# Attention output stage: placement of the gated tiles in SBUF, its order relative to the attention core, and renamed or re-wrapped declarations

A Trainium2 kernel in raw Bass, reviewed for correctness before it was run.

## The reference

~~~python
import numpy as np
import jax
import jax.numpy as jnp
def _softmax(x, axis=-1):
    return jax.nn.softmax(x, axis=axis)
def _gelu(x):
    return jax.nn.gelu(x, approximate=True)
def _silu(x):
    return jax.nn.silu(x)
def _sigmoid(x):
    return jax.nn.sigmoid(x)
def _layernorm(x, axis=-1, eps=1e-05):
    m = jnp.mean(x, axis=axis, keepdims=True)
    v = jnp.var(x, axis=axis, keepdims=True)
    return (x - m) / jnp.sqrt(v + eps)
def _scatter_add(tgt, idx, src, axis=0):
    return tgt.at[idx].add(src)
def _segment_sum(src, seg, n):
    return jax.ops.segment_sum(src, seg, n)
kernel_name = 'mk_macaron_d1_jaxref_r4_e4f333'
def setup_inputs(seed: int=0):
    np.random.seed(seed)
    _w = jnp.asarray
    def _L0_attn_setup():
        import jax, jax.numpy as jnp
        import numpy as np
        from jax import lax
        B, L, D = (2, 1024, 512)
        K, KQ, M, H = (32, 4, 8, 8)
        MEM = K * H
        FLAT = K * H * M
        CONV_W = 4
        DIM_SWIGLU = H * 3 * 2
        N_DECAY = K - 4
        def _forward(x, W_mem, conv_k, W_q, theta, decay_slopes, anchor_slopes, score_scale, W_re, W_im, norm_scale, W_out):
            b, l, d = x.shape
            z = x @ W_mem
            z = lax.conv_general_dilated(z, conv_k, window_strides=(1,), padding=[(CONV_W - 1, 0)], dimension_numbers=('NHC', 'HIO', 'NHC'), feature_group_count=MEM + K)
            k_val = z[..., :MEM].reshape(b, l, K, H)
            s_raw = z[..., MEM:].reshape(b, l, K, 1)
            q = (x @ W_q).reshape(b, l, KQ, H, M, 2)
            q_re, q_im = (q[..., 0], q[..., 1])
            pos = jnp.arange(l, dtype=jnp.float32)
            slopes_d = jax.nn.softplus(decay_slopes).reshape(1, 1, -1, 1)
            slopes_a = jax.nn.softplus(anchor_slopes).reshape(1, 1, -1, 1)
            dist = jnp.maximum(jnp.float32(l - 1) - pos, 0.0)
            log_w = jnp.concatenate([-slopes_d * dist[None, :, None, None], -slopes_a * pos[None, :, None, None]], axis=2)
            log_p = jnp.clip(score_scale[None, None, :, None] * s_raw, -20.0, 20.0)
            p_w = jnp.exp(log_p + log_w)
            phi = k_val[..., None] * theta
            re_k, im_k = (jnp.cos(phi), jnp.sin(phi))
            pw5 = p_w[..., None]
            merged = jnp.concatenate([p_w.squeeze(-1), (pw5 * re_k).reshape(b, l, FLAT), (pw5 * im_k).reshape(b, l, FLAT)], axis=-1)
            cs = jnp.cumsum(merged, axis=1)
            den = cs[..., :K]
            num_re = cs[..., K:K + FLAT]
            num_im = cs[..., K + FLAT:]
            inv_den = 1.0 / jnp.maximum(den[..., None], 0.0001)
            state_re = num_re.reshape(b, l, K, H, M) * inv_den[..., None]
            state_im = num_im.reshape(b, l, K, H, M) * inv_den[..., None]
            n_rep = K // KQ
            q_re = jnp.repeat(q_re, n_rep, axis=2)
            q_im = jnp.repeat(q_im, n_rep, axis=2)
            out_re = jnp.sum(state_re * q_re + state_im * q_im, axis=-1)
            out_im = jnp.sum(state_im * q_re - state_re * q_im, axis=-1)
            out_re = out_re * norm_scale
            out_im = out_im * norm_scale
            y = jnp.einsum('blkh,khn->blkn', out_re, W_re) + jnp.einsum('blkh,khn->blkn', out_im, W_im)
            y_val, y_gate = jnp.split(y, 2, axis=-1)
            y = (y_val * jax.nn.silu(y_gate)).reshape(b, l, -1)
            return y @ W_out
        key = jax.random.key(seed)
        ks = jax.random.split(key, 8)
        x = jax.random.normal(ks[0], (B, L, D), dtype=jnp.float32)
        W_mem = jax.random.normal(ks[1], (D, MEM + K), dtype=jnp.float32) / np.sqrt(D)
        conv_k = jax.random.normal(ks[2], (CONV_W, 1, MEM + K), dtype=jnp.float32) * 0.3
        W_q = jax.random.normal(ks[3], (D, KQ * H * M * 2), dtype=jnp.float32) / np.sqrt(D)
        theta = jnp.asarray(np.tile(np.geomspace(0.001, 3.0, M).reshape(1, 1, 1, 1, M), (1, 1, K, H, 1)), dtype=jnp.float32)
        decay_slopes = jnp.asarray(np.log(np.expm1(np.geomspace(0.001, 0.1, N_DECAY))), dtype=jnp.float32)
        anchor_slopes = jnp.asarray(np.log(np.expm1(np.geomspace(0.01, 0.1, 4))), dtype=jnp.float32)
        score_scale = jnp.ones((K,), dtype=jnp.float32)
        g = np.sqrt(2.0 / (H + DIM_SWIGLU))
        W_re = jax.random.normal(ks[4], (K, H, DIM_SWIGLU), dtype=jnp.float32) * g
        W_im = jax.random.normal(ks[5], (K, H, DIM_SWIGLU), dtype=jnp.float32) * g
        norm_scale = jnp.ones((1, 1, K, H), dtype=jnp.float32)
        W_out = jax.random.normal(ks[6], (K * H * 3, D), dtype=jnp.float32) / np.sqrt(K * H * 3)
        return {'x': x, 'W_mem': W_mem, 'conv_k': conv_k, 'W_q': W_q, 'theta': theta, 'decay_slopes': decay_slopes, 'anchor_slopes': anchor_slopes, 'score_scale': score_scale, 'W_re': W_re, 'W_im': W_im, 'norm_scale': norm_scale, 'W_out': W_out}
    _L0_attn_in = _L0_attn_setup()
    def _L0_ffn_setup():
        import jax, jax.numpy as jnp
        import numpy as np
        K = 2
        def gelu(v):
            return jax.nn.gelu(v, approximate=False)
        key = jax.random.key(seed)
        ks = jax.random.split(key, 10)
        B, S, D, H, E = (4, 512, 512, 256, 8)
        SH = 2 * H
        u = lambda k_, shape, b: jax.random.uniform(k_, shape, jnp.float32, -b, b)
        return {'x': jax.random.normal(ks[0], (B, S, D), jnp.float32), 'gate_w': u(ks[1], (D, E), 1.0 / D), 'w1': u(ks[2], (E, D, H), 1.0 / D), 'b1': u(ks[3], (E, H), 1.0 / np.sqrt(D)), 'w2': u(ks[4], (E, H, D), 1.0 / H), 'b2': u(ks[5], (E, D), 1.0 / np.sqrt(H)), 'shared_w1': u(ks[6], (D, SH), 1.0 / D), 'shared_b1': u(ks[7], (SH,), 1.0 / np.sqrt(D)), 'shared_w2': u(ks[8], (SH, D), 1.0 / SH), 'shared_b2': u(ks[9], (D,), 1.0 / np.sqrt(SH))}
    _L0_ffn_in = _L0_ffn_setup()
    _d = {'L0_attn_x': _L0_attn_in['x'], 'L0_attn_W_mem': _L0_attn_in['W_mem'], 'L0_attn_conv_k': _L0_attn_in['conv_k'], 'L0_attn_W_q': _L0_attn_in['W_q'], 'L0_attn_theta': _L0_attn_in['theta'], 'L0_attn_decay_slopes': _L0_attn_in['decay_slopes'], 'L0_attn_anchor_slopes': _L0_attn_in['anchor_slopes'], 'L0_attn_score_scale': _L0_attn_in['score_scale'], 'L0_attn_W_re': _L0_attn_in['W_re'], 'L0_attn_W_im': _L0_attn_in['W_im'], 'L0_attn_norm_scale': _L0_attn_in['norm_scale'], 'L0_attn_W_out': _L0_attn_in['W_out'], 'L0_ffn_gate_w': _L0_ffn_in['gate_w'], 'L0_ffn_w1': _L0_ffn_in['w1'], 'L0_ffn_b1': _L0_ffn_in['b1'], 'L0_ffn_w2': _L0_ffn_in['w2'], 'L0_ffn_b2': _L0_ffn_in['b2'], 'L0_ffn_shared_w1': _L0_ffn_in['shared_w1'], 'L0_ffn_shared_b1': _L0_ffn_in['shared_b1'], 'L0_ffn_shared_w2': _L0_ffn_in['shared_w2'], 'L0_ffn_shared_b2': _L0_ffn_in['shared_b2']}
    _x0 = _d['L0_attn_x']
    _d['L0_attn_x'] = jax.random.normal(jax.random.fold_in(jax.random.key(seed), 1), (4, 512, 512), dtype=_x0.dtype)
    del _x0
    return _d
def reference(L0_attn_x, L0_attn_W_mem, L0_attn_conv_k, L0_attn_W_q, L0_attn_theta, L0_attn_decay_slopes, L0_attn_anchor_slopes, L0_attn_score_scale, L0_attn_W_re, L0_attn_W_im, L0_attn_norm_scale, L0_attn_W_out, L0_ffn_gate_w, L0_ffn_w1, L0_ffn_b1, L0_ffn_w2, L0_ffn_b2, L0_ffn_shared_w1, L0_ffn_shared_b1, L0_ffn_shared_w2, L0_ffn_shared_b2):
    def _L0_attn_ref(x, W_mem, conv_k, W_q, theta, decay_slopes, anchor_slopes, score_scale, W_re, W_im, norm_scale, W_out):
        import jax, jax.numpy as jnp
        import numpy as np
        from jax import lax
        B, L, D = (2, 1024, 512)
        K, KQ, M, H = (32, 4, 8, 8)
        MEM = K * H
        FLAT = K * H * M
        CONV_W = 4
        DIM_SWIGLU = H * 3 * 2
        N_DECAY = K - 4
        def _forward(x, W_mem, conv_k, W_q, theta, decay_slopes, anchor_slopes, score_scale, W_re, W_im, norm_scale, W_out):
            b, l, d = x.shape
            z = x @ W_mem
            z = lax.conv_general_dilated(z, conv_k, window_strides=(1,), padding=[(CONV_W - 1, 0)], dimension_numbers=('NHC', 'HIO', 'NHC'), feature_group_count=MEM + K)
            k_val = z[..., :MEM].reshape(b, l, K, H)
            s_raw = z[..., MEM:].reshape(b, l, K, 1)
            q = (x @ W_q).reshape(b, l, KQ, H, M, 2)
            q_re, q_im = (q[..., 0], q[..., 1])
            pos = jnp.arange(l, dtype=jnp.float32)
            slopes_d = jax.nn.softplus(decay_slopes).reshape(1, 1, -1, 1)
            slopes_a = jax.nn.softplus(anchor_slopes).reshape(1, 1, -1, 1)
            dist = jnp.maximum(jnp.float32(l - 1) - pos, 0.0)
            log_w = jnp.concatenate([-slopes_d * dist[None, :, None, None], -slopes_a * pos[None, :, None, None]], axis=2)
            log_p = jnp.clip(score_scale[None, None, :, None] * s_raw, -20.0, 20.0)
            p_w = jnp.exp(log_p + log_w)
            phi = k_val[..., None] * theta
            re_k, im_k = (jnp.cos(phi), jnp.sin(phi))
            pw5 = p_w[..., None]
            merged = jnp.concatenate([p_w.squeeze(-1), (pw5 * re_k).reshape(b, l, FLAT), (pw5 * im_k).reshape(b, l, FLAT)], axis=-1)
            cs = jnp.cumsum(merged, axis=1)
            den = cs[..., :K]
            num_re = cs[..., K:K + FLAT]
            num_im = cs[..., K + FLAT:]
            inv_den = 1.0 / jnp.maximum(den[..., None], 0.0001)
            state_re = num_re.reshape(b, l, K, H, M) * inv_den[..., None]
            state_im = num_im.reshape(b, l, K, H, M) * inv_den[..., None]
            n_rep = K // KQ
            q_re = jnp.repeat(q_re, n_rep, axis=2)
            q_im = jnp.repeat(q_im, n_rep, axis=2)
            out_re = jnp.sum(state_re * q_re + state_im * q_im, axis=-1)
            out_im = jnp.sum(state_im * q_re - state_re * q_im, axis=-1)
            out_re = out_re * norm_scale
            out_im = out_im * norm_scale
            y = jnp.einsum('blkh,khn->blkn', out_re, W_re) + jnp.einsum('blkh,khn->blkn', out_im, W_im)
            y_val, y_gate = jnp.split(y, 2, axis=-1)
            y = (y_val * jax.nn.silu(y_gate)).reshape(b, l, -1)
            return y @ W_out
        return _forward(x, W_mem, conv_k, W_q, theta, decay_slopes, anchor_slopes, score_scale, W_re, W_im, norm_scale, W_out)
    def _L0_ffn_ref(x, gate_w, w1, b1, w2, b2, shared_w1, shared_b1, shared_w2, shared_b2):
        import jax, jax.numpy as jnp
        import numpy as np
        K = 2
        def gelu(v):
            return jax.nn.gelu(v, approximate=False)
        B, S, D = x.shape
        E = gate_w.shape[1]
        xf = x.reshape(-1, D)
        logits = xf @ gate_w
        top_logits, top_idx = jax.lax.top_k(logits, K)
        top_gates = jax.nn.softmax(top_logits, axis=-1)
        gates = jnp.sum(jax.nn.one_hot(top_idx, E, dtype=xf.dtype) * top_gates[..., None], axis=1)
        h = gelu(jnp.einsum('nd,edh->neh', xf, w1) + b1)
        out_e = jnp.einsum('neh,ehd->ned', h, w2) + b2
        routed = jnp.einsum('ne,ned->nd', gates, out_e)
        shared = gelu(xf @ shared_w1 + shared_b1) @ shared_w2 + shared_b2
        return (routed + shared).reshape(B, S, D)
    x = L0_attn_x
    x = x + 0.5 * _L0_ffn_ref(_layernorm(x, axis=-1), L0_ffn_gate_w, L0_ffn_w1, L0_ffn_b1, L0_ffn_w2, L0_ffn_b2, L0_ffn_shared_w1, L0_ffn_shared_b1, L0_ffn_shared_w2, L0_ffn_shared_b2)
    x = x + _L0_attn_ref(_layernorm(x, axis=-1), L0_attn_W_mem, L0_attn_conv_k, L0_attn_W_q, L0_attn_theta, L0_attn_decay_slopes, L0_attn_anchor_slopes, L0_attn_score_scale, L0_attn_W_re, L0_attn_W_im, L0_attn_norm_scale, L0_attn_W_out)
    x = x + 0.5 * _L0_ffn_ref(_layernorm(x, axis=-1), L0_ffn_gate_w, L0_ffn_w1, L0_ffn_b1, L0_ffn_w2, L0_ffn_b2, L0_ffn_shared_w1, L0_ffn_shared_b1, L0_ffn_shared_w2, L0_ffn_shared_b2)
    return x
_drawn_inputs = setup_inputs
def setup_inputs(seed=0):
    import zlib
    import numpy as np
    out = dict(_drawn_inputs(seed))
    spreads = {'L0_attn_score_scale': (1.0, 0.6), 'L0_attn_norm_scale': (1.0, 0.2)}
    factors = {'L0_ffn_gate_w': 3.769,
     'L0_ffn_w1': 29.089,
     'L0_ffn_b1': 29.73,
     'L0_ffn_w2': 8.0,
     'L0_ffn_b2': 3.142,
     'L0_ffn_shared_w1': 29.065,
     'L0_ffn_shared_b1': 28.931,
     'L0_ffn_shared_w2': 8.0,
     'L0_ffn_shared_b2': 2.953}
    for name, (base, spread) in spreads.items():
        noise = np.random.default_rng([zlib.crc32(name.encode()), seed]).standard_normal(out[name].shape)
        drawn = base * np.exp(spread * noise) if base else spread * noise
        out[name] = jnp.asarray(drawn.astype(out[name].dtype))
    for name, factor in factors.items():
        out[name] = (out[name] * factor).astype(out[name].dtype)
    return out
~~~

## The kernel before

This version passed the check below.

Parts that the change does not touch are left out, as marked.

~~~python
import math
from contextlib import ExitStack
import numpy as np
import concourse.bass as bass
from concourse import mybir
from concourse.alu_op_type import AluOpType as ALU
F32 = mybir.dt.float32
F32R = mybir.dt.float32r
I32 = mybir.dt.int32
ACT = mybir.ActivationFunctionType
AX = mybir.AxisListType
P = 128
TWO_PI = 6.283185
class Line:
    def __init__(self, sem):
        self.sem, self.value = sem, 0
    def mark(self, instruction, by=1):
        instruction.then_inc(self.sem, by)
        self.value += by
        return (self, self.value)
class Readers(dict):
    def __init__(self):
# ... lines 23 to 38 left out
def macaron(nc, x, w_mem, conv_k, w_q, theta, decay, anchor, score_scale, w_re, w_im, norm_scale,
            w_out, gate_w, w1, b1, w2, b2, sw1, sb1, sw2, sb2, out):
    B, T, D = x.shape
    E, _, H = w1.shape
    SH = sw1.shape[1]
    K, HH, N2 = w_re.shape
    M = theta.shape[4]
    KQ = w_q.shape[1] // (HH * M * 2)
    CW = conv_k.shape[0]
    KH = K * HH
    KC = D // P
    TB = T // P
    HALVES = KH // P
    EC = H // P
    SC = SH // P
    NV = N2 // 2
    VT = K * NV // P
    ND = decay.shape[0]
    KT = P // HH
    QUARTERS = 2 * HALVES
    QV = KT // 2 * NV
    VH = VT // HALVES
    KPQ = K // KQ
    QH = KQ // HALVES
    assert (P, T, D) == (128, 512, 512) and HH * M * 2 == P and K == 32 and CW == 4 and 2 * QV == 3 * P
    ctx = ExitStack()
    with ctx:
        def sb(name, shape, dt=F32):
            return ctx.enter_context(nc.sbuf_tensor(name, shape, dt))
        def line(name):
            return Line(ctx.enter_context(nc.semaphore(name)))
        NW = 2
        w1_ring = sb("w1_ring", [P, NW, 2, KC, H], F32R)
        w2_ring = sb("w2_ring", [P, NW, 2, EC, D], F32R)
        sw1_sb = sb("sw1_sb", [P, 2, KC, SH], F32R)
        sw2_sb = sb("sw2_sb", [P, 2, SC, D], F32R)
        gate_sb = sb("gate_sb", [P, KC, 2, E], F32R)
        gate_raw = sb("gate_raw", [P, KC, E])
        bias_sb = sb("bias_sb", [P, E * EC + SC])
        wmem_sb = sb("wmem_sb", [P, KC, KH + K])
        wq_sb = sb("wq_sb", [P, KC, KQ, 2, M, HH])
        wbd_sb = sb("wbd_sb", [P, QUARTERS, 2, 2 * P])
        wout_sb = sb("wout_sb", [P, VT, D])
        conv_sb = sb("conv_sb", [P, HALVES + 1, CW])
        theta_sb = sb("theta_sb", [P, HALVES, M])
        norm_sb = sb("norm_sb", [P, HALVES])
        scale_sb = sb("scale_sb", [K, 1])
        G0 = 2 * K
        logw_sb = sb("logw_sb", [K, T])
        BR = 3 * (E + 1)
        bias_parts = sb("bias_parts", [BR, 2, T], F32R)
        b2_sb = bias_parts[:, 0, :]
        ident = sb("ident", [P, P])
        rep_sb = sb("rep_sb", [K, KH])
        before = sb("before", [P, E, E])
        minus_half = sb("minus_half", [P, TB])
        half_pi = sb("half_pi", [P, 1])
        zero1 = sb("zero1", [P, 1])
        slope = sb("slope", [K, 8])
        xin = sb("xin", [P, TB, D])
        norms = {user: (sb(f"stats_{user}", [P, TB, 6]), sb(f"mv_{user}", [P, TB, 2]),
                        sb(f"rstd_{user}", [P, 3, TB])) for user in ("ffn", "attn")}
        xnT = sb("xnT", [P, 2, KC, T], F32R)
        NHB = 3
        hT = sb("hT", [P, NHB, T])
        NHP = 2
        hparts = sb("hparts", [P, NHP, 2, T], F32R)
        NGB = 2
        gateT = sb("gateT", [P, NGB, T])
        lg = sb("lg", [P, TB, E])
        cmp_a = sb("cmp_a", [P, TB, E, E])
        cmp_b = sb("cmp_b", [P, TB, E, E])
        rank = sb("rank", [P, TB, E])
        top = sb("top", [P, TB])
        ge = sb("ge", [P, TB, E])
        GC = G0 // 2
        gcols = sb("gcols", [P, TB, GC + E])
        NRES = TB
        res = sb("res", [P, NRES, D])
        kval = sb("kval", [P, HALVES, T])
        pwx = sb("pwx", [P, HALVES, T])
        high_rows = sb("high_rows", [P, 2, T])
        pw = high_rows[0:K, :, :]
        gT = bias_parts[:, 1, :]
        gate_rows = high_rows[G0 + GC:G0 + GC + E, 0, :]
        logitsT = high_rows[G0:G0 + 2 * E, 1, :]
        outT = sb("outT", [P, HALVES, 2, T])
        NQX = 2
        qx = sb("qx", [P, NQX, 2, T])
        core = sb("core", [P, 20 * 256])
        turn = core[:, 0:2 * T].rearrange("p (s t) -> p s t", s=2)
        trig = core[:, 2 * T:6 * T].rearrange("p (s c t) -> p s c t", s=2, c=2)
        run = core[:, 6 * T:8 * T].rearrange("p (c t) -> p c t", c=2)
        prod = core[:, 8 * T:10 * T].rearrange("p (c t) -> p c t", c=2)
        anT = core[:, 2 * T:6 * T].rearrange("p (c t) -> p c t", c=KC)
        ZP = T + CW - 1
        zT = core[:, 6 * T:6 * T + 2 * 516].rearrange("p (s t) -> p s t", s=2)
        qT = outT[:, 1, :, :]
        yT = [kval[:, 0, :], pwx[:, 0, :], outT[:, 0, 0, :]] + [core[:, v * T:(v + 1) * T] for v in range(VH)]
        acc = ctx.enter_context(nc.psum_tensor("acc", [P, TB, D], F32))
        hps = ctx.enter_context(nc.psum_tensor("hps", [P, 2, T], F32))
        misc = ctx.enter_context(nc.psum_tensor("misc", [P, 2, T], F32))
        x1_dram = nc.dram_tensor("x1_rows", (B, T, D), F32).ap()
        x2_dram = nc.dram_tensor("x2_rows", (B, T, D), F32).ap()
        q_dram = nc.dram_tensor("q_cols", (KQ, M, HH, 2, T), F32)
        g_dram = nc.dram_tensor("gate_cols", (E, T), F32)
        w1_dram = nc.dram_tensor("w1_parts", (E, P, 2, KC, H), F32).ap()
        w2_dram = nc.dram_tensor("w2_parts", (E, P, 2, EC, D), F32).ap()
        w_dram = (w1_dram, w2_dram)
        pe, act, dve, pool = line("s_pe"), line("s_act"), line("s_dve"), line("s_pool")
        row_buffers = {"xin": xin, "res": res}
        l_res = [line(f"s_res{i}") for i in range(NRES)]
        l_rows = {"xin": [line(f"s_xin{i}") for i in range(TB)], "res": l_res}
        l_gst = line("s_gate_store")
        l_gate = [line(f"s_gate{i}") for i in range(NGB)]
        l_qst = [line(f"s_q_store{i}") for i in range(2)]
        l_qx = [line(f"s_qx{i}") for i in range(NQX)]
        l_out = [line(f"s_out_half{i}") for i in range(HALVES)]
        l_const = line("s_const")
        l_b2 = line("s_b2_low")
        l_shared = [line(f"s_shared_w{i}") for i in (1, 2)]
        l_attn = line("s_attn_weights")
        l_raw = [[line(f"s_raw{i}_{n}") for n in range(NW)] for i in (1, 2)]
        l_w = [[line(f"s_w{i}_{n}") for n in range(NW)] for i in (1, 2)]
        lines = [pe, act, dve, pool, *l_rows["xin"], *l_res, l_gst, *l_gate, *l_qst, *l_qx, *l_out, l_const, l_b2,
                 *l_shared,
                 l_attn, *l_raw[0], *l_raw[1], *l_w[0], *l_w[1]]
        PARTS = ((0, 0), (0, 1), (1, 0))
        PE, VE, SE, GE, SP = nc.tensor, nc.vector, nc.scalar, nc.gpsimd, nc.sync
        waits = Waits()
        need = waits.need
        free = Readers()
        turns = {}
        def take(name, n):
            i = turns.get(name, 0)
            while (name, i % n) in free.held:
                i += 1
                assert i <= turns.get(name, 0) + n, f"no slot of {name} is free"
            turns[name] = i + 1
            free.held.add((name, i % n))
            return i % n
        def section_end():
            for ln in lines:
                need(SP, (ln, ln.value))
            nc.all_engine_barrier()
            nums = [ln.sem for ln in lines]
            for s in nums:
                GE.sem_clear(s)
            nc.all_engine_barrier()
            for ln in lines:
                ln.value = 0
            waits.passed.clear()
            free.clear()
            turns.clear()
        def section_joint():
            for ln in lines:
                need(SP, (ln, ln.value))
            for eng in (VE, SE, GE):
                for ln in (pe, act, dve, pool):
                    need(eng, (ln, ln.value))
        def row_tile(dram, b, tb):
            return bass.AP(dram.tensor, dram.offset + b * (T * D) + tb * P * D, [[D, P], [1, D]])
        def normalise(buf, src, b):
            xin = row_buffers[buf]
            stats, mv, rstd = norms["ffn" if buf == "xin" else "attn"]
            need(SP, free.get(buf))
            loaded = [ln.mark(SP.dma_start(xin[:, tb, :], row_tile(src, b, tb)), 16)
                      for tb, ln in enumerate(l_rows[buf])]
            yield
            for tb in range(TB):
                need(VE, loaded[tb])
                s = dve.mark(VE.bn_stats(stats[:, tb, :], xin[:, tb, :]))
            need(VE, s)
            for tb in range(TB):
                s = dve.mark(VE.bn_aggr(mv[:, tb, :], stats[:, tb, :]))
            need(GE, s)
            r, v, u = rstd[:, 0, :], rstd[:, 1, :], rstd[:, 2, :]
            need(GE, pool.mark(GE.tensor_scalar(v, mv[:, :, 1], 1e-5, None, ALU.add)))
            need(GE, pool.mark(GE.tensor_tensor(r, v, minus_half[:, :], ALU.pow)))
            need(GE, pool.mark(GE.tensor_tensor(u, r, r, ALU.mult)))
            need(GE, pool.mark(GE.tensor_tensor(u, u, v, ALU.mult)))
            need(GE, pool.mark(GE.tensor_scalar(u, u, -0.5, 1.5, ALU.mult, ALU.add)))
            rstd_ready = pool.mark(GE.tensor_tensor(r, r, u, ALU.mult))
            yield
            need(VE, rstd_ready)
            yield [dve.mark(VE.tensor_scalar(xin[:, tb, :], xin[:, tb, :], mv[:, tb, 0:1],
                                             rstd[:, 0, tb:tb + 1], ALU.subtract, ALU.mult))
                   for tb in range(TB)]
        def turn_tile(buf, tb, ready):
            xin = row_buffers[buf]
            bank = take("misc", 2)
            need(PE, ready, free.get(("misc", bank)))
            for c in range(KC):
                t = PE.transpose(misc[:, bank, c * P:(c + 1) * P], xin[:, tb, c * P:(c + 1) * P],
                                 ident[:, :])
            free[buf] = pe.mark(t)
            return bank, free[buf], misc[:, bank, :].rearrange("p (c t) -> p c t", c=KC)
        def turn_into(dst, tb, normalised):
            bank, turned, cols = turn_tile("res", tb, normalised[tb])
            need(SE, turned)
            free["misc", bank] = act.mark(SE.copy(dst[:, :, tb * P:(tb + 1) * P], cols))
            return free["misc", bank]
        def turn_into_parts(dst, tb, normalised):
            need(SE, free.get("xnT"))
            need(VE, free.get("xnT"))
            bank, turned, cols = turn_tile("xin", tb, normalised[tb])
            high, low = (dst[:, i, :, tb * P:(tb + 1) * P] for i in range(2))
            need(SE, turned)
            need(VE, act.mark(SE.copy(high, cols)))
            free["misc", bank] = dve.mark(VE.tensor_tensor(low, cols, high.bitcast(F32),
                                                           ALU.subtract))
            return free["misc", bank]
        def gates(xn_ready, result):
            bank = take("misc", 2)
            need(PE, xn_ready, free.get(("misc", bank)))
            for c in range(KC):
                PE.matmul(misc[0:2 * E, bank, :], gate_sb[:, c, :, :].rearrange("p i e -> p (i e)"),
                          xnT[:, 0, c, :], start=c == 0, stop=False)
                t = PE.matmul(misc[0:E, bank, :], gate_sb[:, c, 0, :], xnT[:, 1, c, :],
                              start=False, stop=c == KC - 1)
            need(VE, pe.mark(t), free.get("logitsT"))
            s = dve.mark(VE.tensor_copy(logitsT, misc[0:2 * E, bank, :]))
            free["misc", bank] = s
            yield
            bank = take("misc", 2)
            need(PE, s, free.get(("misc", bank)))
            for tb in range(TB):
                t = PE.transpose(misc[:, bank, tb * 2 * E:(tb + 1) * 2 * E],
                                 logitsT[:, tb * P:(tb + 1) * P],
                                 ident[G0:G0 + 2 * E, G0:G0 + 2 * E])
            free["logitsT"] = pe.mark(t)
            need(VE, free["logitsT"])
            halves = misc[:, bank, 0:TB * 2 * E].rearrange("p (t i e) -> p t i e", i=2, e=E)
            need(VE, dve.mark(VE.tensor_copy(lg[:, :, :], halves[:, :, 1, :])))
# ... lines 273 to 347 left out
        TILES = [("shared", j) for j in range(SC)] + [("routed", j) for j in range(E * EC)]
        NT = len(TILES)
        SHARE = {1: 0.75, 2: 1.0}
        LOAD_TIME, STATS_TIME, NORM_TIME = 1.0, 4.0, 1.0
        NORM_LEAD = 3
        LAG = 3
        GATE_WORK = 3
        def ffn(jobs, turned=False, following=None, started=None):
# ... lines 356 to 444 left out
            for k in range(total + LAG):
# ... lines 446 to 448 left out
                if k < total:
# ... lines 450 to 460 left out
                    if kind == "routed" and j % EC == 0:
                        g = take("gateT", NGB)
                        need(SP, st["stored"], free.get(("gateT", g)))
                        st["gate"][e] = (g, l_gate[g].mark(
                            SP.dma_start(gateT[:, g, :], bass.AP(g_dram, e * T, [[0, P], [1, T]])), 16))
                        free["g_dram"] = st["gate"][e][1]
                    bank = take("hps", 2)
                    need(PE, st["xn"], free.get(("hps", bank)))
                    if kind == "routed":
                        need(PE, st["w", e, 0])
                    for c in range(KC):
                        for i, (wp, xp) in enumerate(PARTS):
                            w = sw1_sb[:, wp, c, j * P:(j + 1) * P] if kind == "shared" else \
                                w1_ring[:, e % NW, wp, c, (j % EC) * P:(j % EC + 1) * P]
                            t = PE.matmul(hps[:, bank, :], w, xnT[:, xp, c, :],
                                          start=c == 0 and i == 0, stop=c == KC - 1 and i == 2)
                    made = pe.mark(t)
                    free["xnT"] = made
                    if kind == "routed" and j % EC == EC - 1:
# ... lines 480 to 487 left out
                if k < total:
# ... lines 489 to 491 left out
                    bias = bias_sb[:, at:at + 1]
                    ready = act.mark(SE.activation(hT[:, slot, :], hps[:, bank, :], ACT.Gelu,
                                                   bias=bias))
                    free["hps", bank] = ready
                    hidden[k] = (slot, ready)
                if k >= LAG and not late:
                    accumulate(k - LAG)
                if k < total and n < GATE_WORK:
                    next(st["gates"])
                if k < total and n == NT // 2 - NORM_LEAD:
                    if q + 1 < len(jobs):
                        coming = normalise("xin", jobs[q + 1][0], jobs[q + 1][2])
                        state[q + 1]["norm"] = coming
                    elif following is not None:
                        coming = normalise("xin", *following)
                        last = {"norm": coming}
                    else:
                        coming = None
                if k < total and n in (NT // 2 - NORM_LEAD, NT // 2) and coming:
                    next(coming)
                if k == total and following is not None:
                    columns(last, k)
                yield 2.55
        def load_rows(src, b, tb):
            s = take("res", NRES)
            need(SP, free.get(("res", s)))
            return s, l_res[s].mark(SP.dma_start(res[:, s, :], row_tile(src, b, tb)), 16)
        def store_rows(slot_loaded, dst, b, tb, result, ready, factor):
            s, loaded = slot_loaded
            need(VE, ready, loaded)
            summed = dve.mark(VE.scalar_tensor_tensor(res[:, s, :], result, factor, res[:, s, :],
                                                      ALU.mult, ALU.add))
            need(SP, summed)
            free["res", s] = l_res[s].mark(SP.dma_start(row_tile(dst, b, tb), res[:, s, :]), 16)
            return summed
        def spread(half, i, *ready):
            bank = take("misc", 2)
            need(PE, *ready, free.get(("misc", bank)))
            return bank, pe.mark(PE.matmul(misc[:, bank, :], rep_sb[:, half * P:(half + 1) * P],
                                           pw[:, i, :], start=True, stop=True))
        def attention_inputs(norm):
            yield LOAD_TIME
            next(norm)
            yield STATS_TIME
            normalised = next(norm)
            yield NORM_TIME
            for tb in range(TB):
# ... lines 539 to 543 left out
            def memory_input(turn, i):
                rowsn = P if i < HALVES else K
                bank = take("misc", 2)
                need(PE, an_ready, free.get(("misc", bank)))
                for c in range(KC):
                    t = PE.matmul(misc[0:rowsn, bank, :], wmem_sb[:, c, i * P:i * P + rowsn],
                                  anT[:, c, :], start=c == 0, stop=c == KC - 1)
                z = zT[0:rowsn, turn % 2, :]
                free["anT"] = pe.mark(t)
                need(SE, free["anT"], convolved.get(turn - 2))
                need(VE, dve.mark(VE.memset(z[:, 0:CW - 1], 0.0)))
                s = act.mark(SE.copy(z[:, CW - 1:ZP], misc[0:rowsn, bank, :]))
                free["misc", bank] = s
                need(VE, s)
                o = kval[:, i, :] if i < HALVES else pw[:, 0, :]
                s = dve.mark(VE.tensor_scalar(o, z[:, 0:T], conv_sb[0:rowsn, i, 0:1], None, ALU.mult))
                for k in range(1, CW):
                    need(VE, s)
                    s = dve.mark(VE.scalar_tensor_tensor(o, z[:, k:k + T],
                                                         conv_sb[0:rowsn, i, k:k + 1], o,
                                                         ALU.mult, ALU.add))
                convolved[turn] = free["kval"] = s
                return s
            def query_input(q):
                bank = take("misc", 2)
                need(PE, free.get(("misc", bank)))
                for c in range(KC):
                    t = PE.matmul(misc[:, bank, :], wq_sb[:, c, q, :, :, :].rearrange("p a b c -> p (a b c)"),
                                  anT[:, c, :], start=c == 0, stop=c == KC - 1)
                t = pe.mark(t)
                free["anT"] = t
                need(SE, t, free.get(("qT", q % 2)))
                s = act.mark(SE.copy(qT[:, q % 2, :], misc[:, bank, :]))
                free["misc", bank] = s
                need(SP, s)
                free["qT", q % 2] = l_qst[q % 2].mark(
                    SP.dma_start(bass.AP(q_dram, q * P * T, [[T, 2], [2 * T, M * HH], [1, T]]), qT[:, q % 2, :]), 16)
            s = memory_input(0, HALVES)
            yield 1.5
            for q in range(QH):
                query_input(q)
                yield 1.5
            need(VE, s)
            p, den = pw[:, 0, :], pw[:, 1, :]
            need(VE, dve.mark(VE.tensor_scalar(p, p, scale_sb[:, 0:1], 20.0, ALU.mult, ALU.min)))
            s = dve.mark(VE.scalar_tensor_tensor(p, p, -20.0, logw_sb[:, :], ALU.max, ALU.add))
            need(SE, s)
            weights = act.mark(SE.activation(p, p, ACT.Exp))
            memory_input(1, 0)
            yield 1.5
            for q in range(QH, KQ):
                query_input(q)
                yield 1.5
            need(VE, weights)
            need(VE, dve.mark(VE.tensor_tensor_scan(den, p, zero1[0:K, 0:1].broadcast_to([K, T]), 0.0,
                                                    ALU.add, ALU.add)))
            need(VE, dve.mark(VE.tensor_scalar(den, den, 1e-4, None, ALU.max)))
            memory_input(2, 1)
            yield 1.5
            for half in range(HALVES):
                bank, t = spread(half, 0, weights)
                need(SE, t)
                free["misc", bank] = act.mark(SE.copy(pwx[:, half, :], misc[:, bank, :]))
            free["spread"] = free["misc", bank]
            yield 1.0
        def attention_core(b):
            steps = [(half, m) for half in range(HALVES) for m in range(M)]
            front = {}
            def load_queries(n):
                half, m = steps[n]
                s = n % NQX
                need(SP, free.get(("qx", s)), *[(ln, ln.value) for ln in l_qst])
                for g in range(QH):
                    q = half * QH + g
                    src = bass.AP(q_dram, q * P * T + m * HH * 2 * T,
                                  [[0, KPQ], [2 * T, HH], [1, 2 * T]])
                    at = l_qx[s].mark(SP.dma_start(qx[g * KPQ * HH:(g + 1) * KPQ * HH, s, :, :], src), 16)
                front[n, "q"] = at
            def phases(n):
                half, m = steps[n]
                s = n % 2
                f, nearest = turn[:, s, :], prod_int(s)
                th = theta_sb[:, half, m:m + 1]
                need(VE, free.get(("turn", s)), free["kval"])
                r = dve.mark(VE.tensor_scalar(nearest, kval[:, half, :], th, None, ALU.mult))
                need(VE, r)
                r = dve.mark(VE.scalar_tensor_tensor(f, kval[:, half, :], th, nearest,
                                                     ALU.mult, ALU.subtract))
                need(SE, r, free.get(("trig", s)), free.get("anT"))
                a = act.mark(SE.activation(trig[:, s, 0, :], f, ACT.Abs))
                act.mark(SE.activation(trig[:, s, 1, :], f, ACT.Sin, scale=TWO_PI))
                need(SE, a)
                a = act.mark(SE.activation(trig[:, s, 0, :], trig[:, s, 0, :], ACT.Sin,
                                           scale=-TWO_PI, bias=half_pi[:, 0:1]))
                free["turn", s] = a
# ... lines 639 to 641 left out
            def sums(n):
                half, m = steps[n]
                s, qs = n % 2, n % NQX
                cs = trig[:, s, :, :]
                need(VE, front[n], free["spread"])
                w = dve.mark(VE.tensor_tensor(cs, cs, pwx[:, half, None, :].broadcast_to([P, 2, T]),
                                              ALU.mult))
                yield 1.6
                need(VE, w)
# ... lines 651 to 658 left out
                need(VE, w, front[n, "q"])
                w = dve.mark(VE.tensor_tensor(prod[:, :, :], run[:, :, :], qx[:, qs, :, :], ALU.mult))
                yield 1.6
                need(VE, w)
                back = bass.AP(run.tensor, run.offset + T, [list(run.ap[0]), [-T, 2], [1, T]])
                w3 = dve.mark(VE.tensor_tensor(qx[:, qs, :, :], back, qx[:, qs, :, :], ALU.mult))
                yield 1.6
                re, im = outT[:, half, 0, :], outT[:, half, 1, :]
                if m == 0:
                    dve.mark(VE.tensor_tensor(re, prod[:, 0, :], prod[:, 1, :], ALU.add))
# ... lines 669 to 676 left out
                    need(VE, w)
                    dve.mark(VE.tensor_tensor(re, re, prod[:, 0, :], ALU.add))
                    need(VE, w3)
                    w3 = dve.mark(VE.tensor_tensor(im, im, qx[:, qs, 0, :], ALU.add))
                free["qx", qs] = w3
                yield 1.6
                if m == M - 1:
                    bank, t = spread(half, 1, free["den"])
                    need(VE, t, w3)
                    for part in range(2):
                        w3 = dve.mark(VE.scalar_tensor_tensor(
                            qx[:, qs, part, :], outT[:, half, part, :], norm_sb[:, half:half + 1],
                            misc[:, bank, :], ALU.mult, ALU.mult))
                    free["misc", bank] = w3
                    need(SP, w3)
                    for i in range(2):
                        for part in range(2):
                            moved = l_out[half].mark(SP.dma_start(
                                outT[part * 64:(part + 1) * 64, half, i, :],
                                qx[i * 64:(i + 1) * 64, qs, part, :]), 16)
                    free["qx", qs] = moved
                    free["outT", half] = moved
                    yield 1.8
            load_queries(0)
            phases(0)
            phases(1)
            free["den"] = dve.mark(VE.reciprocal(pw[:, 1, :], pw[:, 1, :]))
            yield 0.0
            for n in range(len(steps)):
                if n + 1 < len(steps):
                    load_queries(n + 1)
                yield 1.6
                yield from sums(n)
                if n == M:
                    early = output_tiles(0)
                if n >= M:
                    next(early, None)
        def output_tiles(half):
            psum = {"misc": misc, "hps": hps}
            for v in range(half * VH, (half + 1) * VH):
                sources = {0: [(0, 0)], 1: [(0, 1), (1, 0)], 2: [(1, 1)]}[v % VH]
                banks = []
                for vg, pair in enumerate(("misc", "hps")):
                    bank = take(pair, 2)
                    banks.append(bank)
                    need(PE, free["outT", half], free.get((pair, bank)))
                    for i, (quarter, tile) in enumerate(sources):
                        w = wbd_sb[:, 2 * half + quarter, vg, tile * P:(tile + 1) * P]
                        t = PE.matmul(psum[pair][:, bank, :], w, outT[:, half, quarter, :],
                                      start=i == 0, stop=i == len(sources) - 1)
                    t = pe.mark(t)
                need(SE, t, free["outT", half])
                s = act.mark(SE.activation(yT[v], hps[:, banks[1], :], ACT.Silu))
                free["hps", banks[1]] = s
                yield 1.7
                need(VE, s)
                free["yT"] = dve.mark(VE.tensor_tensor(yT[v], misc[:, banks[0], :], yT[v], ALU.mult))
                free["misc", banks[0]] = free["yT"]
                yield 1.7
        def attention_output(b):
            yield from output_tiles(HALVES - 1)
            for tb in range(TB):
                loaded = load_rows(x1_dram, b, tb)
                bank = take("misc", 2)
                need(PE, free["yT"], free.get(("misc", bank)))
                for v in range(VT):
                    t = PE.matmul(misc[:, bank, :], yT[v][:, tb * P:(tb + 1) * P], wout_sb[:, v, :],
                                  start=v == 0, stop=v == VT - 1)
                free["misc", bank] = store_rows(loaded, x2_dram, b, tb, misc[:, bank, :],
                                                pe.mark(t), 1.0)
                yield 5.1
        def chain(*parts):
            for p in parts:
                yield from p
        def together(a, f, share=1.0):
            ta = tf = 0.0
            live = [a, f]
            while live:
                g = live[0] if len(live) == 1 else (a if ta <= tf else f)
                try:
                    c = next(g)
                except StopIteration:
                    live.remove(g)
                    continue
                if g is a:
                    ta += c * share
                else:
                    tf += c
        def section(b, second_ffn, first_ffn):
            jobs = []
            if first_ffn:
                jobs.append((x, x1_dram, b + 1, load_weights))
            if second_ffn:
                jobs.append((x2_dram, out, b - 1, load_weights))
            following = (x, min(b + 2, B - 1) if isinstance(b, int) else B - 1) if first_ffn else None
            other = ffn(jobs, turned=first_ffn, following=following)
            norm = normalise("res", x1_dram, b)
            next(norm)
            next(other)
            together(chain(attention_inputs(norm), attention_core(b), attention_output(b)),
                     other, SHARE[len(jobs)])
            if first_ffn:
# ... lines 779 to 783 left out
        def turned_rows(n, dst, *ready):
            bank = take("misc", 2)
            need(PE, *ready, free.get(("misc", bank)))
            t = pe.mark(PE.transpose(misc[:, bank, 0:n], vec_rows[0:n, :], ident[0:n, 0:n]))
            need(VE, t)
            free["misc", bank] = dve.mark(VE.tensor_copy(dst, misc[:, bank, 0:n]))
            return free["misc", bank]
        core_raw = core[:, 0:4096].rearrange("p (i n) -> p i n", i=2)
        core_rest = core[:, 4096:5120]
        vec_rows = core_rest[:, 0:P]
        w_raw = core_rest[:, P:P + QUARTERS * N2].rearrange("p (g n) -> p g n", g=QUARTERS)
# ... lines 795 to 799 left out
        def pg(i):
            return pool.mark(i)
        ctx.enter_context(nc.allow_non_contiguous_dma(reason="small vectors, loaded once"))
        pg(GE.memset(minus_half[:, :], -0.5))
        need(GE, pg(GE.memset(ident[:, :], 0.0)))
        ident_ready = pg(GE.affine_select(out=ident[:, :], in_=ident[:, :], compare_op=ALU.not_equal,
                                          fill=1.0, base=0, pattern=[[-1, P]], channel_multiplier=1))
        norm0 = normalise("xin", x, 0)
        next(norm0)
        job0 = ffn([(x, x1_dram, 0, raw_weights)], following=(x, 1), started=norm0)
        load(l_const, gate_raw[:, :, :], gate_w.rearrange("(c p) e -> p c e", p=P), SE)
        load(l_const, vec_rows[0:E * EC, :], b1.rearrange("e (c p) -> (e c) p", p=P), SE)
        load(l_const, vec_rows[E * EC:E * EC + SC, :], sb1.rearrange("(c p) -> c p", p=P), SE)
        b2_raw, b2_rest = outT[0:BR, 0, 0, :], gT
        for i in range(3):
            load(l_const, b2_raw[i * (E + 1):i * (E + 1) + E, :], b2, SE)
            load(l_const, b2_raw[i * (E + 1) + E:(i + 1) * (E + 1), :],
                 sb2.rearrange("(a d) -> a d", a=1), SE)
        load(l_shared[0], core_raw[:, 0, :].rearrange("p (c h) -> p c h", c=KC),
# ... lines 819 to 823 left out
        pg(GE.memset(gcols[:, :, 0:2 * (E + 1)], 1.0))
        pg(GE.memset(gcols[:, :, 2 * (E + 1):GC + E], 0.0))
        pg(GE.memset(before[:, :, :], 1.0))
        need(GE, pg(GE.memset(rep_sb[:, :], 1.0)))
        pg(GE.affine_select(out=before[:, :, :], in_=before[:, :, :], compare_op=ALU.is_gt, fill=0.0,
                            base=0, pattern=[[1, E], [-1, E]], channel_multiplier=0))
        need(GE, pg(GE.affine_select(out=rep_sb[:, :], in_=rep_sb[:, :], compare_op=ALU.is_ge, fill=0.0,
                                     base=0, pattern=[[1, KH]], channel_multiplier=-HH)))
        consts = pg(GE.affine_select(out=rep_sb[:, :], in_=rep_sb[:, :], compare_op=ALU.is_ge, fill=0.0,
                                     base=HH - 1, pattern=[[-1, KH]], channel_multiplier=HH))
        need(PE, ident_ready, consts)
        need(VE, consts)
        need(SE, consts)
        for eng in (PE, SE, VE):
            need(eng, (l_const, l_const.value))
        turned_rows(E * EC + SC, bias_sb[:, :])
        next(norm0)
        need(VE, dve.mark(VE.tensor_copy(b2_sb, b2_raw)))
        need(SP, dve.mark(VE.tensor_tensor(b2_rest, b2_raw, b2_sb.bitcast(F32), ALU.subtract)))
        b2_ready = load(l_b2, b2_sb[E + 1:2 * (E + 1), :].bitcast(F32),
                        b2_rest[E + 1:2 * (E + 1), :].bitcast(F32))
        gate_parts = gate_sb[:, :, :, :].rearrange("p c i e -> p i c e")
        for raw, dst, there in ((gate_raw[:, :, :], gate_parts, None),
# ... lines 847 to 851 left out
            need(VE, there)
            need(VE, act.mark(SE.copy(dst[:, 0, :, :], raw)))
            s = dve.mark(VE.tensor_tensor(dst[:, 1, :, :], raw, dst[:, 0, :, :].bitcast(F32),
                                          ALU.subtract))
# ... lines 856 to 961 left out
_INS = ["L0_attn_x", "L0_attn_W_mem", "L0_attn_conv_k", "L0_attn_W_q", "L0_attn_theta",
# ... lines 963 to 966 left out
def kernel(**inputs):
# ... lines 968 to 971 left out
    for name in _INS:
        a = np.ascontiguousarray(inputs[name])
        arrays[f"in_{name}"] = a
        args.append(nc.dram_tensor(f"in_{name}", a.shape, mybir.dt.from_np(a.dtype),
                                   kind="ExternalInput").ap())
    args.append(nc.dram_tensor("out_rows", inputs["L0_attn_x"].shape, F32, kind="ExternalOutput").ap())
# ... lines 978 to 981 left out
~~~

## The change

The gated output tiles of both halves are now produced by one generator, `attention_output`, which runs after the attention core has finished. The six product tiles `yT` lie side by side in the `core` scratch, which the core no longer needs by then. The SiLU of each gate goes through a two-slot buffer `sil`, also in `core`. The row buffer gets a new name, and the size of `zT` is derived from `ZP`.

~~~diff
--- before.py
+++ after.py
@@ -82,10 +82,10 @@
         conv_sb = sb("conv_sb", [P, HALVES + 1, CW])
         theta_sb = sb("theta_sb", [P, HALVES, M])
         norm_sb = sb("norm_sb", [P, HALVES])
         scale_sb = sb("scale_sb", [K, 1])
+        logw_sb = sb("logw_sb", [K, T])
         G0 = 2 * K
-        logw_sb = sb("logw_sb", [K, T])
         BR = 3 * (E + 1)
         bias_parts = sb("bias_parts", [BR, 2, T], F32R)
         b2_sb = bias_parts[:, 0, :]
         ident = sb("ident", [P, P])
@@ -116,13 +116,13 @@
         NRES = TB
         res = sb("res", [P, NRES, D])
         kval = sb("kval", [P, HALVES, T])
         pwx = sb("pwx", [P, HALVES, T])
-        high_rows = sb("high_rows", [P, 2, T])
-        pw = high_rows[0:K, :, :]
+        few_rows = sb("few_rows", [P, 2, T])
+        pw = few_rows[0:K, :, :]
         gT = bias_parts[:, 1, :]
-        gate_rows = high_rows[G0 + GC:G0 + GC + E, 0, :]
-        logitsT = high_rows[G0:G0 + 2 * E, 1, :]
+        gate_rows = few_rows[G0 + GC:G0 + GC + E, 0, :]
+        logitsT = few_rows[G0:G0 + 2 * E, 1, :]
         outT = sb("outT", [P, HALVES, 2, T])
         NQX = 2
         qx = sb("qx", [P, NQX, 2, T])
         core = sb("core", [P, 20 * 256])
@@ -131,11 +131,12 @@
         run = core[:, 6 * T:8 * T].rearrange("p (c t) -> p c t", c=2)
         prod = core[:, 8 * T:10 * T].rearrange("p (c t) -> p c t", c=2)
         anT = core[:, 2 * T:6 * T].rearrange("p (c t) -> p c t", c=KC)
         ZP = T + CW - 1
-        zT = core[:, 6 * T:6 * T + 2 * 516].rearrange("p (s t) -> p s t", s=2)
+        zT = core[:, 6 * T:6 * T + 2 * (ZP + 1)].rearrange("p (s t) -> p s t", s=2)
         qT = outT[:, 1, :, :]
-        yT = [kval[:, 0, :], pwx[:, 0, :], outT[:, 0, 0, :]] + [core[:, v * T:(v + 1) * T] for v in range(VH)]
+        yT = core[:, 0:VT * T].rearrange("p (v t) -> p v t", v=VT)
+        sil = core[:, VT * T:(VT + 2) * T].rearrange("p (s t) -> p s t", s=2)
         acc = ctx.enter_context(nc.psum_tensor("acc", [P, TB, D], F32))
         hps = ctx.enter_context(nc.psum_tensor("hps", [P, 2, T], F32))
         misc = ctx.enter_context(nc.psum_tensor("misc", [P, 2, T], F32))
         x1_dram = nc.dram_tensor("x1_rows", (B, T, D), F32).ap()
@@ -159,9 +160,10 @@
         l_shared = [line(f"s_shared_w{i}") for i in (1, 2)]
         l_attn = line("s_attn_weights")
         l_raw = [[line(f"s_raw{i}_{n}") for n in range(NW)] for i in (1, 2)]
         l_w = [[line(f"s_w{i}_{n}") for n in range(NW)] for i in (1, 2)]
-        lines = [pe, act, dve, pool, *l_rows["xin"], *l_res, l_gst, *l_gate, *l_qst, *l_qx, *l_out, l_const, l_b2,
+        lines = [pe, act, dve, pool, *l_rows["xin"], *l_res, l_gst, *l_gate, *l_qst, *l_qx, *l_out, l_const,
+                 l_b2,
                  *l_shared,
                  l_attn, *l_raw[0], *l_raw[1], *l_w[0], *l_w[1]]
         PARTS = ((0, 0), (0, 1), (1, 0))
         PE, VE, SE, GE, SP = nc.tensor, nc.vector, nc.scalar, nc.gpsimd, nc.sync
@@ -576,9 +578,10 @@
                 s = act.mark(SE.copy(qT[:, q % 2, :], misc[:, bank, :]))
                 free["misc", bank] = s
                 need(SP, s)
                 free["qT", q % 2] = l_qst[q % 2].mark(
-                    SP.dma_start(bass.AP(q_dram, q * P * T, [[T, 2], [2 * T, M * HH], [1, T]]), qT[:, q % 2, :]), 16)
+                    SP.dma_start(bass.AP(q_dram, q * P * T, [[T, 2], [2 * T, M * HH], [1, T]]),
+                                 qT[:, q % 2, :]), 16)
             s = memory_input(0, HALVES)
             yield 1.5
             for q in range(QH):
                 query_input(q)
@@ -706,16 +709,14 @@
                 if n + 1 < len(steps):
                     load_queries(n + 1)
                 yield 1.6
                 yield from sums(n)
-                if n == M:
-                    early = output_tiles(0)
-                if n >= M:
-                    next(early, None)
-        def output_tiles(half):
+        def attention_output(b):
+            core_done = free["outT", HALVES - 1]
             psum = {"misc": misc, "hps": hps}
-            for v in range(half * VH, (half + 1) * VH):
-                sources = {0: [(0, 0)], 1: [(0, 1), (1, 0)], 2: [(1, 1)]}[v % VH]
+            for v in range(VT):
+                half, j = v // VH, v % VH
+                sources = {0: [(0, 0)], 1: [(0, 1), (1, 0)], 2: [(1, 1)]}[j]
                 banks = []
                 for vg, pair in enumerate(("misc", "hps")):
                     bank = take(pair, 2)
                     banks.append(bank)
@@ -724,24 +725,24 @@
                         w = wbd_sb[:, 2 * half + quarter, vg, tile * P:(tile + 1) * P]
                         t = PE.matmul(psum[pair][:, bank, :], w, outT[:, half, quarter, :],
                                       start=i == 0, stop=i == len(sources) - 1)
                     t = pe.mark(t)
-                need(SE, t, free["outT", half])
-                s = act.mark(SE.activation(yT[v], hps[:, banks[1], :], ACT.Silu))
+                need(SE, t, core_done, free.get(("sil", v % 2)))
+                s = act.mark(SE.activation(sil[:, v % 2, :], hps[:, banks[1], :], ACT.Silu))
                 free["hps", banks[1]] = s
                 yield 1.7
                 need(VE, s)
-                free["yT"] = dve.mark(VE.tensor_tensor(yT[v], misc[:, banks[0], :], yT[v], ALU.mult))
-                free["misc", banks[0]] = free["yT"]
+                s = dve.mark(VE.tensor_tensor(yT[:, v, :], misc[:, banks[0], :], sil[:, v % 2, :],
+                                              ALU.mult))
+                free["misc", banks[0]] = s
+                free["sil", v % 2] = s
                 yield 1.7
-        def attention_output(b):
-            yield from output_tiles(HALVES - 1)
             for tb in range(TB):
                 loaded = load_rows(x1_dram, b, tb)
                 bank = take("misc", 2)
-                need(PE, free["yT"], free.get(("misc", bank)))
+                need(PE, s, free.get(("misc", bank)))
                 for v in range(VT):
-                    t = PE.matmul(misc[:, bank, :], yT[v][:, tb * P:(tb + 1) * P], wout_sb[:, v, :],
+                    t = PE.matmul(misc[:, bank, :], yT[:, v, tb * P:(tb + 1) * P], wout_sb[:, v, :],
                                   start=v == 0, stop=v == VT - 1)
                 free["misc", bank] = store_rows(loaded, x2_dram, b, tb, misc[:, bank, :],
                                                 pe.mark(t), 1.0)
                 yield 5.1
~~~

## The check

The check is the build for the chip, then a run in the instruction-level simulator with its race detector on. The run must end, and the outputs must be finite and agree with the reference within bounds. The ways it can end:

A. it passes
B. a data race: two accesses to the same memory (SBUF, PSUM or DRAM) that nothing orders, a PSUM bank conflict among them
C. a semaphore race: a wait that different increments can meet, or an increment or clear that is not ordered with a wait and can change what the wait sees
D. deadlock or hang: instructions wait on each other for ever, whether the build finds the cycle, the simulator stops, or the run times out
E. NaN or inf turns up in an output or on the way
F. wrong values: finite, but they differ from the reference by more than the check allows
G. a read of memory that was never written or still holds another tile's data, or an access out of bounds
H. the build refuses the kernel: no space, an operand or instruction that the hardware rules do not allow, or a check of the builder such as low-precision accumulation
I. the chip stops the program with an error

## The review, before the run

**Aliasing in `core` carries the most risk.** `core` has 20*256 = 5120 columns, which is 10T. VT = 32*24/128 = 6, so `yT` takes 0..6T, over `turn` (0..2T) and `trig`/`anT` (2T..6T). `sil` takes 6T..8T, over `run` and most of `zT`. `yT` and `sil` are disjoint and stay inside 10T.

- **First write to `sil` (ScalarE).** It waits on `core_done = free["outT", HALVES - 1]`. The generator body starts only when `chain` reaches it, so this is the current section's mark. Those DMAs are issued after `need(SP, w3)`, where `w3` is the core's last VectorE instruction. Every scan, product and rotated product on `run` precedes it on VectorE or was waited for by it.
- **Write to `yT` (VectorE).** `need(VE, s)` waits for the SiLU, which itself follows `core_done`. ScalarE's reads of `turn` and writes of `trig` are earlier in the same ScalarE stream. VectorE's own uses of those bytes are complete through `w3`.
- **Reuse of `sil`.** Slot v % 2 is rewritten at v+2 behind `free.get(("sil", v % 2))`, the mark of the multiply that read it. Three trips per slot, each guarded.
- **Read of `yT` (TensorE).** After the loop `s` is the VectorE mark of v = 5. `need(PE, s, ...)` therefore covers all six tiles, because the VectorE count is cumulative.

**Next section.** `section_end` is a barrier, and `section_joint` makes VectorE, ScalarE and GpSimd wait for `pe`, `act`, `dve` and `pool`. Even without these, the write of `anT` follows `need(SE, turned)`, a later mark in TensorE order than the matmuls that read `yT`. The write of `zT` over `sil` follows a VectorE memset, which comes after the last read of `sil`. The loss of `free["yT"]` matters only if an omitted line reads it; its two visible readers are replaced.

**PSUM.** Each trip takes one `misc` and one `hps` bank, each 512 fp32, exactly one bank. TensorE waits on `free.get((pair, bank))`. `hps` is released before any yield. `misc` is held over one yield and released before the next take, so this path holds at most one of two banks. The old version also held at most one bank here across a yield. VectorE's multiply has one PSUM input and one SBUF input, within the limit the Trainium skill's "PSUM — Partial Sum Buffer" page sets.

**Semaphores.** `l_out[half]` receives four DMAs of 16, or 64 per section, and the wait is for the running total after all four. That is the full-count rule of the skill page "DMA: Bandwidth & Descriptors". No line is added, and `lines` has the same members after the re-wrap.

**Deadlock.** Every `need` names a mark already emitted, so the emission order is a valid execution order. The attention path is longer by three tiles after the core, which changes only the interleaving.

**Indices and values.** `half, j = v // VH, v % VH` with VH = 3 selects the same `sources`, `wbd_sb` slices and `wout_sb[:, v, :]` as before. TensorE waits for `free["outT", half]` before each read. SiLU and multiply are the same operations, no longer in place. All 128 partitions and 512 columns of each tile are written before the final matmuls read them.

**Declarations.** `2 * (ZP + 1)` is 2*516, as before. `few_rows` keeps the shape and partition ranges of `high_rows`. Moving `logw_sb` above `G0` swaps no two allocations. SBUF use is unchanged.

**Least trusted place.** It is the reuse of `run` as `sil`, which rests on one transitive chain from `w3` through SP and the `l_out` DMAs to ScalarE. The chain is complete. What remains is an omitted line that still names `high_rows`, `output_tiles` or `free["yT"]`.

A 93%, B 2%, C 0.5%, D 0.5%, E 0.5%, F 1%, G 0.5%, H 1.5%, I 0.5%.

Forecast: A.

## The result

The version passed the check.

## Which parts matter

Each of these was run through the same check:

- the change without its part at lines 86 to 87 (from `G0 = 2 * K`) of the kernel before: passed the check

## Why

The riskiest place is `sil`. It occupies 6T to 8T of `core`, the same bytes as `run`.

For the first three trips `half` is 0, so of the core's two output marks TensorE waits only for `free["outT", 0]`. The wait on its mark `t` therefore does not by itself show ScalarE that half 1 is finished. The term that does is `core_done` in `need(SE, t, core_done, free.get(("sil", v % 2)))`.

That mark belongs to the four output DMAs of half 1, issued after `need(SP, w3)`. `w3` is the last VectorE instruction of the core. The `dve` count is cumulative, so every earlier VectorE access to `run` is complete when it is reached.

Without `core_done`, the first SiLU could overwrite `run` while VectorE still worked on half 1. A wait on a `misc` bank freed by `w3` might cover some trips, but only by the turn of the banks (not run).

The moment at which `core_done` is read also matters. `attention_output` contains yields, so its body runs only when `chain` reaches it, after the core has stored the new mark. Reading the entry while the section was being set up would find no entry (not run).

The six `yT` tiles cover 0 to 6T, over `turn` and `trig`. VectorE writes them after `need(VE, s)`, where `s` is the SiLU. ScalarE's earlier reads of `turn` and writes of `trig` precede that SiLU on the same engine. VectorE's own earlier uses precede `w3`, which the SiLU waited for.

Numbers: VT is 6, so `yT` and `sil` need 8T columns, and `core` has 10T. The tiles do not overlap each other. Two more tiles would fill `core`, and a third would run past it.

`sil` has two slots for six trips. Trips 2 and 3 reuse the slots of trips 0 and 1, and trips 4 and 5 reuse those of 2 and 3. `free["sil", v % 2] = s` holds the mark of the multiply that read the slot. A guard on the SiLU's own mark would not protect that read (not run).

For `yT` the final matmuls wait on one value, the `s` of the last multiply. This covers six tiles because all six multiplies mark `dve` in order. If `s` still held the ScalarE mark of the last SiLU, this wait would not cover the last product (not run). The reassignment `s = dve.mark(VE.tensor_tensor(yT[:, v, :], ...` prevents that.

In the next section ScalarE's `zT` copy falls on the bytes of `sil`. It waits for `free["anT"]`, a TensorE mark later than the `wout_sb` matmuls, which themselves waited for the last multiply. `anT` falls on `yT` tiles 2 to 5, and its copies wait for transposes that also come later on TensorE.

The values are unchanged: the same `sources`, weight slices, SiLU and product are used, and `2 * (ZP + 1)` is still 2*516.

One part was removed on its own: without the part at lines 86 to 87, around `G0 = 2 * K` and the declaration of `logw_sb`, the version also passed. That part is not needed for the result. The run says nothing about which parts of the output stage matter.

No run removed `core_done` or the `sil` guard, so the account of what each prevents rests on reading. The bodies of `Waits` and `Readers` and the calls that join sections are not printed above, so how much of the cross-section order comes from a barrier is not settled.

## On a chip

The pass does not show how exact the chip's SiLU is. The Trainium skill's page "ScalarE: Activation LUTs" says that results come from piecewise cubic tables, are not fp32-exact and should be measured where precision matters; its printed budgets do not list SiLU. No run on a chip is shown.

## The review in hindsight

The forecast was right. The deciding step was the first one: laying out `yT` at 0 to 6T and `sil` at 6T to 8T against `turn`, `trig` and `run`, then tracing `core_done` back through SP to `w3`. Noting that "The generator body starts only when `chain` reaches it" closed the question of a stale mark.

One reason given is flawed: "The write of `zT` over `sil` follows a VectorE memset". The line is `need(VE, dve.mark(VE.memset(z[:, 0:CW - 1], 0.0)))`, so VectorE waits for the memset and ScalarE does not. ScalarE's copy into `z` is ordered by `need(SE, free["anT"], convolved.get(turn - 2))`, through TensorE's later marks. The conclusion stands, but the memset does not carry it.

The remark that a leftover use of an old name could sit in omitted lines was a fair reserve, and the pass closes it for the names Python would have failed on.

## What to carry to other kernels

When a stage's temporaries move into scratch that an earlier stage used, map the column ranges and find, for each engine that writes them, a wait that covers the last use of those bytes by every engine and DMA that touched them. A wait that protects the stage's input may cover only part of the earlier work, as `free["outT", 0]` does here. Check also when a stored mark is read if the code is a generator, and which engine a `need` actually holds back.
